# A change to a kernel

A Trainium2 kernel in raw Bass. Each change is traced through the code before it is run; then its result is given, and at the end why.

## The inputs

From the reference program:

~~~python
kernel_name = 'mk_adaln_d2_jaxref_r8_42ce68'
~~~

The reference program's inputs, by name, type and shape:

~~~text
L0_attn_x: float32 [2, 1024, 128]
L0_attn_W_rvk: float32 [384, 128]
L0_attn_W_out: float32 [128, 128]
L0_attn_time_decay: float32 [128]
L0_attn_time_first: float32 [128]
L0_ffn_Wr: float32 [128, 8]
L0_ffn_br: float32 [8]
L0_ffn_W1: float32 [8, 128, 512]
L0_ffn_b1: float32 [8, 512]
L0_ffn_W2: float32 [8, 512, 128]
L0_ffn_b2: float32 [8, 128]
L0_c: float32 [2, 128]
L0_wmod: float32 [128, 768]
L1_attn_time_maa_x: float32 [1, 1, 128]
L1_attn_time_maa_w: float32 [1, 1, 128]
L1_attn_time_maa_k: float32 [1, 1, 128]
L1_attn_time_maa_v: float32 [1, 1, 128]
L1_attn_time_maa_r: float32 [1, 1, 128]
L1_attn_time_maa_g: float32 [1, 1, 128]
L1_attn_maa_w1: float32 [128, 160]
L1_attn_maa_w2: float32 [5, 32, 128]
L1_attn_time_decay: float32 [1, 1, 128]
L1_attn_td_w1: float32 [128, 64]
L1_attn_td_w2: float32 [64, 128]
L1_attn_u: float32 [16, 8]
L1_attn_Wr: float32 [128, 128]
L1_attn_Wk: float32 [128, 128]
L1_attn_Wv: float32 [128, 128]
L1_attn_Wg: float32 [128, 128]
L1_attn_Wo: float32 [128, 128]
L1_attn_ln_g: float32 [128]
L1_attn_ln_b: float32 [128]
L1_ffn_W1: float32 [8, 512, 128]
L1_ffn_W2: float32 [8, 128, 512]
L1_ffn_Wr: float32 [8, 128]
L1_c: float32 [2, 128]
L1_wmod: float32 [128, 768]
~~~

## The kernel

This version passes the check below. Parts that the changes do not touch are left out, as marked.

~~~python
from contextlib import ExitStack
import numpy as np
import concourse.bass as bass
from concourse import mybir
F32 = mybir.dt.float32
F32R = mybir.dt.float32r
I32 = mybir.dt.int32
ALU = mybir.AluOpType
ACT = mybir.ActivationFunctionType
AX_X = mybir.AxisListType.X
P = 128
NB = 2
T = 1024
# ... lines 14 to 16 left out
BPB = T // BLK
NT = T // P
NE = 8
FH = 512
NC = FH // P
HALVES = 2 * NB
# ... lines 23 to 30 stand in the diff
EMIX = 32
EDEC = 64
# ... lines 33 to 44 left out
KVR_PAIR = ((0, 1, 3), (2, 0, 1))
TABLE = ("gelu_and_others", "silu_and_others")
EXP = ("natural_log_exp_and_others", "exp_and_others")
LOG = "natural_log_exp_and_others"
TANH = ("exp_and_others", "gelu_and_others", "silu_and_others", "sigmoid_and_others")
# ... lines 50 to 74 stand in the diff
    for _ in parts:
        pass
def merged(order, **streams):
    for parts in streams.values():
        next(parts, None)
    for item in order.split():
        for _ in range(int(item[1:] or 1)):
            next(streams[item[0]], None)
    for parts in streams.values():
        run(parts)
def woven(*stages):
    due = [[next(parts), parts] for parts in stages]
    while due:
        first = min(due, key=lambda d: d[0])
        yield first[0]
        first[0] = next(first[1], None)
# ... lines 91 to 95 left out
def program(nc, x_d, wrvk_d, wout0_d, cols_d, wmod_d, wp_d, b1_d, b2_d, br_d, wr_d,
            maaw1_d, maaw2_d, tdw1_d, tdw2_d, wproj_d, const_d, out_d, gate_d):
    h_rows = [nc.dram_tensor(f"h_rows{h}", (T, P), F32, kind="Internal").ap() for h in range(HALVES)]
    y_rows = [nc.dram_tensor(f"y_rows{h}", (TOPK * T, P), F32, kind="Internal").ap() for h in range(HALVES)]
    with ExitStack() as ctx:
        def sb(name, shape, dt=F32):
            return ctx.enter_context(nc.sbuf_tensor(name, shape, dt))
        def sem(name):
            return ctx.enter_context(nc.semaphore(name))
        x = sb("x", [P, N])
        H = sb("H", [P, NB, T + 1])
        w_ring = sb("w_ring", [P, WR, 2 * FH])
        xg = sb("xg", [P, XG, P])
# ... lines 109 to 122 left out
        cond = sb("cond", [P, 2 * NB])
        one_c = sb("one_c", [P, 2, 2, NB])
# ... lines 125 to 131 stand in the diff
        maaw2 = sb("maaw2", [P, P])
        maaw2g = sb("maaw2g", [EMIX, P])
# ... lines 134 to 137 left out
        ident = consts[:, 9, :]
# ... lines 139 to 146 left out
        pidx = sb("pidx", [P, 1])
# ... lines 148 to 157 left out
        mine = sb("mine", [P, TOPK, NT, NE])
        spot = sb("spot", [P, 4, TOPK * NT])
        over = sb("over", [P, NQ, NE])
        who = sb("who", [P, 2, NQ])
        inblk = sb("inblk", [P, TOPK * NT, 2, NQ])
        ohq = sb("ohq", [P, TOPK * NT, NQ])
        skip = sb("skip", [P, NQ])
        expert = sb("expert", [P, 2, NQ], I32)
        dest = sb("dest", [P, 2, NQ], I32)
# ... lines 167 to 173 stand in the diff
        def blk(ap, i):
            return ap[:, i * BLK:(i + 1) * BLK]
        def view(width):
            a = arena[:, at[0]:at[0] + width]
            at[0] += width
# ... lines 179 to 181 left out
        ln_end = at[0]
        A0 = []
# ... lines 184 to 187 left out
        at[0] = ln_end
        late = {k: view(T) for k in ("xx", "mixA", "mixB", "td1", "xf0", "xf1")}
        inrow = [arena[:, 2 * T * b:2 * T * (b + 1)].rearrange("p (i j) -> p i j", j=P) for b in range(NB)]
        yt = view(TOPK * T).rearrange("p (k t n) -> p k t n", k=TOPK, n=P)
# ... lines 192 to 200 left out
        PP = ctx.enter_context(nc.psum_tensor("PP", [P, 8, BLK], F32))
        def per_batch(name):
            return [sem(f"{name}{b}") for b in range(NB)]
        s_x = [sem(f"x_loaded{i}") for i in range(NBLK)]
        s_cols, s_small, s_mod_in = sem("cols_loaded"), sem("small_loaded"), sem("mod_loaded")
        s_a0w, s_a1w = sem("attn0_weights_loaded"), sem("attn1_weights_loaded")
        s_const, s_set = sem("consts_loaded"), sem("constants_set")
        s_silu, s_modps, s_mod = sem("cond_silu"), sem("mod_products"), sem("mod_ready")
        s_chain = sem("dve_chain")
        s_mean, s_xc, s_sq = per_batch("ln_mean"), per_batch("ln_centred"), per_batch("ln_squared")
        s_var, s_dg, s_rs = per_batch("ln_var"), per_batch("ln_inverse_on_diagonal"), per_batch("ln_inverse_spread")
        s_h = per_batch("ln_h")
# ... lines 213 to 219 stand in the diff
        s_logit, s_lev, s_lexp = sem("logits"), sem("logits_shifted"), sem("logits_exp")
        s_hps, s_htok, s_hrow = sem("h_turned"), sem("h_turned_copied"), sem("h_rows_stored")
        s_taken, s_rank, s_expert = sem("experts_taken"), sem("ranks_counted"), sem("block_experts")
        s_inrow, s_inv, s_idx = sem("slots_spread"), sem("slots_inverted"), sem("slot_indices")
        s_b1q, s_b2q = sem("block_bias1"), sem("block_bias2")
        s_w = [sem(f"expert_loaded{p}") for p in range(WR)]
        s_xg = [sem(f"rows_gathered{p}") for p in range(XG)]
# ... lines 227 to 233 stand in the diff
        s_ruk, s_q, s_y0 = sem("attn1_ruk"), sem("attn1_q"), sem("attn1_y0")
        s_vsp, s_vb, s_kv = sem("attn1_v_split"), sem("attn1_v_spread"), sem("attn1_kv")
        s_S, s_prod, s_yps, s_y = sem("attn1_state"), sem("attn1_r_state"), sem("attn1_y_added"), sem("attn1_y")
        s_gm, s_gc, s_gs, s_gv = sem("gn_mean"), sem("gn_centred"), sem("gn_squared"), sem("gn_var")
        s_ge, s_gr = sem("gn_inverse_expanded"), sem("gn_inverse_spread")
        s_yn, s_out1, s_done = sem("attn1_gated"), sem("attn1_out"), sem("out_stored")
        def h_blk(i):
            b, o = i // BPB, (i % BPB) * BLK
            return H[:, b, 1 + o:1 + o + BLK]
        def ln_bank(l, b, i):
# ... lines 244 to 249 stand in the diff
            return PP[:, 2 * i:2 * i + 2, :].rearrange("p a n -> p (a n)")
        block = ctx.enter_context(nc.Block())
        def job_bank(b, idx, i):
            return PP[:, (6 if b == 0 else 2 * (idx % 2)) + i, :]
        JOBS = [("mixA", "act"), ("mixB", "act"), ("Mw", "dve"), ("Mk", "dve"), ("td1", "act"), ("Mv", "dve"),
                ("k", "act"), ("td2", "act"), ("Mr", "dve"), ("v", "act"), ("Mg", "dve"), ("r", "act"), ("g", "act")]
        NACT = sum(r == "act" for _, r in JOBS)
        NDVE = len(JOBS) - NACT
        def read_count(b, idx, i):
            who = JOBS[idx][1]
            before = sum(r == who for _, r in JOBS[:idx])
            jobs = NACT if who == "act" else NDVE
            return (s_mxa if who == "act" else s_mxd), BPB * (jobs * b + before) + i + 1
# ... lines 263 to 271 stand in the diff
            for i in range(BPB):
                sp.dma_start(blk(x, i), blk(x_d, i)).then_inc(s_x[i], 16)
            sp.dma_start(H[:, :, 1:1 + 6 * P], wmod_d).then_inc(s_mod_in, 16)
            for i in range(BPB, NBLK):
                sp.dma_start(blk(x, i), blk(x_d, i)).then_inc(s_x[i], 16)
# ... lines 277 to 283 stand in the diff
            sp.dma_start(consts[:], const_d[:, HK:, :]).then_inc(s_const, 16)
            sp.dma_start(maaw1[:], maaw1_d).then_inc(s_a1w, 16)
            sp.dma_start(maaw2[:], maaw2_d[0:P, :]).then_inc(s_a1w, 16)
            sp.dma_start(maaw2g[:], maaw2_d[P:P + EMIX, :]).then_inc(s_a1w, 16)
            sp.dma_start(tdw1[:], tdw1_d).then_inc(s_a1w, 16)
            sp.dma_start(tdw2[:], tdw2_d).then_inc(s_a1w, 16)
            sp.dma_start(wproj[:], wproj_d).then_inc(s_a1w, 16)
            def load_w(h, q):
                n = NQ * h + q
                if n >= WR:
                    sp.wait_ge(s_p2, n - WR + 1)
                e = sp.value_load(expert[0:1, h % 2, q:q + 1], min_val=0, max_val=2 * NE - 1)
                sp.dma_start(w_ring[:, n % WR, :], wp_d[bass.ds(e, 1)].rearrange("o p n -> p (o n)")).then_inc(s_w[n % WR], 16)
            def first_w(h):
                sp.wait_ge(s_expert, h + 1)
                for q in range(WR):
                    load_w(h, q)
            def rows_of_tokens(h):
                for p in range(YR):
# ... lines 303 to 310 stand in the diff
                    load_w(h, q)
                if h == 0:
                    first_w(h + 1)
                rows_of_tokens(h)
                if h in (1, 2):
                    first_w(h + 1)
            for i in range(NBLK):
                sp.wait_ge(s_xup[i // BPB], 3 * BPB + i % BPB + 1)
                sp.dma_start(blk(out_d, i), blk(x, i)).then_inc(s_done, 16)
            sp.wait_ge(s_done, 16 * NBLK)
        @block.gpsimd
# ... lines 322 to 327 stand in the diff
            pool.iota(tile0[:], [[0, NE], [1, NT]], 0, 0, allow_small_or_imprecise_dtypes=True).then_inc(s_set, 1)
            pool.iota(fills[:], [[P, NT]], 0, 0, allow_small_or_imprecise_dtypes=True).then_inc(s_set, 1)
            pool.iota(row1[:], [[P, TOPK * NT]], 1, 1, allow_small_or_imprecise_dtypes=True).then_inc(s_set, 1)
            pool.wait_ge(s_const, 32)
            pool.tensor_copy(sel[:], sel_raw).then_inc(s_set, 1)
            pool.tensor_scalar(headmean[:], headones, 1.0 / HK, None, ALU.mult).then_inc(s_set, 1)
            def gather(h, q):
                n = NQ * h + q
                if q == 0:
                    pool.wait_ge(s_idx, h + 1)
                    pool.wait_ge(s_hrow, 16 * (h + 1))
                if n >= XG:
                    pool.wait_ge(s_xt, n - XG + 1)
                pool.indirect_dma_start(xg[:, n % XG, :], None, h_rows[h],
                                        bass.IndirectOffsetOnAxis(source[:, h % 2, q:q + 1], 0)).then_inc(s_xg[n % XG], 16)
# ... lines 343 to 357 left out
            def states(b):
                for i in range(BPB):
                    for j in range(HK):
# ... lines 361 to 363 left out
                        if n % SLOTS == 0:
                            pool.wait_ge(s_mx, BPB * len(JOBS) * (b + 1))
# ... lines 366 to 393 stand in the diff
        def _(act):
            loaded = [None]
            def table(*sets):
                if loaded[0] not in sets:
                    act.preload_act_table_set(sets[0])
                    loaded[0] = sets[0]
            act.wait_ge(s_cols, 16)
            table(TABLE[1])
            act.activation(cond[:], cols[:, C_COND:C_COND + 2 * NB], ACT.Silu).then_inc(s_silu, 1)
            table(*EXP)
            act.activation(wdec[:], cols[:, C_TD0:C_TD0 + 1], ACT.Exp).then_inc(s_silu, 1)
# ... lines 405 to 410 left out
            def attn0(b):
                A = A0[b]
                def leave(n, func=ACT.Copy):
                    act.wait_ge(s_kvr[b], n + 1)
                    act.activation(A["KVR"[n]], pair(KVR_PAIR[b][n]), func).then_inc(s_ev0[b][n], 1)
                yield
# ... lines 417 to 436 stand in the diff
            def route(h):
                yield
                act.wait_ge(s_lev, h + 1)
                table(*EXP)
                act.activation(sm3[:, 1, :, :], sm3[:, 0, :, :], ACT.Exp).then_inc(s_lexp, 1)
                for k in range(2):
# ... lines 443 to 446 left out
                    act.activation(htok[:, 4 * k:4 * k + 4, :].rearrange("p t n -> p (t n)"), rest, ACT.Copy).then_inc(s_htok, 1)
                act.wait_ge(s_htok, 2 * (h + 1))
                act.dma_start(h_rows[h].rearrange("(t p) n -> p t n", p=P), htok[:]).then_inc(s_hrow, 16)
            def turned(h, g):
                n = NG * h + g
                last = in_group(g)[-1]
                act.wait_ge(s_xt, NQ * h + last + 1)
# ... lines 454 to 458 left out
            def hidden(h, q):
# ... lines 460 to 463 left out
                if h < NB:
# ... lines 465 to 467 left out
                    for c in range(NC):
                        part = slice(c * P, (c + 1) * P)
# ... lines 470 to 474 left out
            def weighted(h, q):
# ... lines 476 to 481 left out
                act.activation(ys[:, n % YR, :], PP[:, 2 + n % 2, 0:P], ACT.Copy,
                               scale=slot_gate[:, h % 2, q:q + 1]).then_inc(s_ys, 1)
            def all_turned():
                for h in range(HALVES):
                    for g in range(NG):
                        yield
                        turned(h, g)
# ... lines 489 to 520 left out
            def decay(b):
                yield
                for i in range(BPB):
                    at = blk(A1[b]["dec"], i)
# ... lines 525 to 527 left out
                for i in range(BPB):
                    at = blk(A1[b]["dec"], i)
# ... lines 530 to 542 left out
            def batch(b):
                yield from layer_norm(0, b)
                yield from attn0(b)
                yield from layer_norm(1, b)
                yield from route(b)
                yield from layer_norm(2, b)
                yield from attn1_proj(b)
                yield from decay(b)
                yield from output_gate(b)
                yield from group_norm(b)
                yield from layer_norm(3, b)
                yield from route(NB + b)
            merged(ORDER["ACT"], a=batch(0), b=batch(1), t=all_turned(), h=all_hidden(), w=all_weighted())
        @block.tensor
        def _(pe):
            def modulation():
                yield
                pe.wait_ge(s_silu, 1)
                pe.wait_ge(s_mod_in, 16)
                for l in range(2):
                    for j in range(6):
                        at0 = (l * 6 + j) * NB
                        last = pe.matmul(PP[:, 0, at0:at0 + NB], H[:, l, 1 + j * P:1 + (j + 1) * P],
                                         cond[:, l * NB:(l + 1) * NB], start=True, stop=True)
                last.then_inc(s_modps, 1)
            def layer_norm(l, b):
# ... lines 569 to 585 left out
                for i in range(BPB):
                    pe.wait_ge(s_sq[b], k0 + i + 1)
                    for n in range(BLK // P):
                        last = pe.matmul(ln_bank(l, b, i)[:, n:n + 1], blk(sq[b], i)[:, n * P:(n + 1) * P],
# ... lines 590 to 595 left out
            def attn0(b):
                for n, at0 in enumerate((2 * P, P, 0)):
# ... lines 598 to 602 left out
                    if b and n:
                        pe.wait_ge(s_ev0[0][n - 1], 1)
                    for i in range(BPB):
                        last = pe.matmul(PP[:, 2 * KVR_PAIR[b][n] + i, :], wrvk[:, at0:at0 + P],
                                         h_blk(BPB * b + i), start=True, stop=True)
                    last.then_inc(s_kvr[b], 1)
            def attn0_out(b):
                yield
                pe.wait_ge(s_wkv[b], 1)
                if b == 0:
                    pe.wait_ge(s_ev0[b][2], 1)
                else:
                    pe.wait_ge(s_h[0], 2 * BPB)
                for i in range(BPB):
                    pe.matmul(side(i), wout0[:], blk(A0[b]["p"], i), start=True, stop=True).then_inc(s_out0[b], 1)
            def route(h):
                F, b = h // NB, h % NB
                yield
# ... lines 621 to 627 stand in the diff
                    pe.wait_ge(s_idx, 1)
                if h == NB:
                    pe.wait_ge(s_h[1], 3 * BPB)
                if h == NB + 1:
                    pe.wait_ge(s_idx, h)
                for n in range(NT):
                    last = pe.matmul(rest[:, n * NE:(n + 1) * NE], H[:, b, 1 + n * P:1 + (n + 1) * P], wr[:, F, :],
                                     start=True, stop=True)
                last.then_inc(s_logit, 1)
                for k in range(2):
# ... lines 638 to 642 left out
                    for n in range(4):
                        at = 1 + (4 * k + n) * P
                        last = pe.transpose(rest[:, n * P:(n + 1) * P], H[:, b, at:at + P], ident)
# ... lines 646 to 653 left out
                for k in range(2):
                    yield
                    pe.wait_ge(s_inrow, 2 * h + k + 1)
                    for n in range(NT):
                        i = NT * k + n
                        last = pe.matmul(rest[:, 0:2 * NQ], inrow[b][:, i, :], inblk[:, i].rearrange("p a q -> p (a q)"),
                                         start=(i == 0), stop=(i == TOPK * NT - 1))
                last.then_inc(s_inv, 1)
            def turned(h, g):
                n = NG * h + g
                if n:
                    pe.wait_ge(s_xs, n)
# ... lines 666 to 680 stand in the diff
                last.then_inc(s_p1, 1)
            def stage2(h, q):
                n = NQ * h + q
                if n >= 2:
                    pe.wait_ge(s_ys, n - 1)
                ps = PP[:, 2 + n % 2, 0:P]
# ... lines 687 to 693 stand in the diff
                                     start=(c == 0 and h >= NB), stop=(c == NC - 1))
                last.then_inc(s_p2, 1)
            def all_turned():
                for h in range(HALVES):
                    for g in range(NG):
                        yield
                        if h == 0 and g == 0:
                            pe.wait_ge(s_ev0[1][0], 1)
                        if h == NB and g == 0:
                            pe.wait_ge(s_h[1], 3 * BPB)
                        turned(h, g)
            def all_first():
                for h in range(HALVES):
                    for q in range(NQ):
                        yield
                        if h == 0 and q == 0:
                            pe.wait_ge(s_ev0[1][1], 1)
                        if h == NB and q == 0:
                            pe.wait_ge(s_mxa, BPB * NB * NACT)
                            pe.wait_ge(s_mxd, BPB * NB * NDVE)
                        stage1(h, q)
            def all_second():
                for h in range(HALVES):
                    for q in range(NQ):
                        yield
                        if h == 0 and q == 0:
# ... lines 720 to 738 stand in the diff
                    for i in range(BPB):
                        yield
                        if idx > b:
                            pe.wait_ge(*read_count(b, idx - 1 - b, i))
                        rows = P
                        if name in ("mixA", "mixB"):
                            pe.wait_ge(s_xmx, BPB * b + i + 1)
                            lhs, rows = (maaw1[:, 0:P], P) if name == "mixA" else (maaw1[:, P:5 * EMIX], EMIX)
                            src = y0[b]
                        elif name[0] == "M":
# ... lines 749 to 755 left out
                        elif name == "td1":
                            pe.wait_ge(s_xf, BPB * 5 * b + i + 1)
                            lhs, src, rows = tdw1[:], xf[b][0], EDEC
# ... lines 759 to 766 left out
            def attn1_state(b):
# ... lines 768 to 794 left out
                def sums(i):
                    for j in range(HK):
                        yield (ST_BLOCK * i + ST_GATHER + j)
                        gather(i, j)
# ... lines 799 to 803 left out
            def group_norm(b):
# ... lines 805 to 811 left out
                for i in range(BPB):
                    pe.wait_ge(s_gs, BPB * b + i + 1)
                    for n in range(BLK // P):
                        last = pe.matmul(side(i)[:, n * heads:(n + 1) * heads], blk(yy[b], i)[:, n * P:(n + 1) * P],
# ... lines 816 to 818 left out
                for i in range(BPB):
                    pe.wait_ge(s_ge, BPB * b + i + 1)
                    for n in range(BLK // P):
                        last = pe.matmul(side(i)[:, n * P:(n + 1) * P], blk(yy[b], i)[:, n * P:(n + 1) * P], ident,
                                         start=True, stop=True)
                    last.then_inc(s_gr, 1)
                yield
                for i in range(BPB):
                    pe.wait_ge(s_yn, BPB * b + i + 1)
                    pe.matmul(side(i), wproj[:, 4, :], blk(y0[b], i), start=True, stop=True).then_inc(s_out1, 1)
            def batch(b):
                yield from layer_norm(0, b)
                yield from attn0(b)
                yield from attn0_out(b)
                yield from layer_norm(1, b)
                yield from route(b)
                yield from finish(b)
                yield from layer_norm(2, b)
                yield from attn1_proj(b)
                yield from attn1_state(b)
# ... lines 839 to 846 stand in the diff
            def link(ins):
                chain[0] += 1
                ins.then_inc(s_chain, 1)
                dve.wait_ge(s_chain, chain[0])
            def col(c):
                return cols[:, c:c + 1]
            def modulation():
                yield
                dve.wait_ge(s_modps, 1)
                link(dve.tensor_copy(mod[:].rearrange("p l j b -> p (l j b)"), PP[:, 0, 0:2 * 6 * NB]))
                for l in range(2):
                    sc, ga = mod[:, l, 1:6:3, :], mod[:, l, 2:6:3, :]
                    dve.tensor_scalar(one_c[:, l], sc, 1.0, None, ALU.add).then_inc(s_mod, 1)
                    link(dve.tensor_scalar(gate_sgn[:, l], ga, 0.0, 2.0, ALU.is_ge, ALU.mult))
                    link(dve.tensor_scalar(gate_sgn[:, l], gate_sgn[:, l], -1.0, None, ALU.add))
                    link(dve.tensor_tensor(gate_abs[:, l], gate_sgn[:, l], ga, ALU.mult))
                    dve.scalar_tensor_tensor(gate[:, l], gate_abs[:, l], GATE_FLOOR, gate_sgn[:, l], ALU.max,
                                             ALU.mult).then_inc(s_mod, 1)
                dve.wait_ge(s_silu, 2)
                link(dve.tensor_scalar(wdec[:], wdec[:], -1.0, None, ALU.mult))
# ... lines 867 to 873 stand in the diff
                v, y, w = at
                link(dve.tensor_scalar(y.bitcast(I32), v.bitcast(I32), -0.5, ROOT_START, ALU.mult, ALU.add))
# ... lines 876 to 879 left out
            def layer_norm(l, b):
# ... lines 881 to 883 left out
                for i in range(BPB):
                    dve.wait_ge(s_mean[b], k0 + i + 1)
                    dve.tensor_tensor(blk(xc[b], i), blk(x, BPB * b + i), ln_bank(l, b, i), ALU.subtract).then_inc(s_xc[b], 1)
# ... lines 887 to 893 left out
                for i in range(BPB):
                    dve.tensor_tensor(blk(sq[b], i).rearrange("p (t n) -> p t n", n=P),
                                      ident.unsqueeze(1).broadcast_to([P, BLK // P, P]),
                                      ln_rs[:, 1, i, :].unsqueeze(2).broadcast_to([P, BLK // P, P]),
                                      ALU.mult).then_inc(s_dg[b], 1)
                for i in range(BPB):
# ... lines 900 to 904 left out
                                                  ln_bank(l, b, i), ALU.mult, ALU.mult))
                    dve.tensor_scalar(h_blk(k), blk(xc[b], i), mod[:, L, 3 * half, b:b + 1], None, ALU.add).then_inc(s_h[b], 1)
# ... lines 907 to 913 stand in the diff
                prev = A["pp"][:, 0:T]
                dve.wait_ge(s_ev0[b][0], 1)
                dve.tensor_tensor_scan(A["pp"][:, 1:T + 1], wdec[:, 0:1].broadcast_to([P, T]), A["K"], NEG_BIG,
                                       ALU.add, ALU.max).then_inc(s_pp[b], 1)
# ... lines 918 to 971 stand in the diff
                    k = BPB * b + i
                    dve.wait_ge(s_out0[b], i + 1)
                    dve.scalar_tensor_tensor(blk(x, k), side(i), gate[:, 0, 0, b:b + 1], blk(x, k),
                                             ALU.mult, ALU.add).then_inc(s_xup[b], 1)
            def over_experts(k):
                return small[:, k, :].unsqueeze(2).broadcast_to([P, NT, NE])
            def route(h):
                F, b, p = h // NB, h % NB, h % 2
                logits = rest[:, 0:NT * NE].rearrange("p (t e) -> p t e", e=NE)
# ... lines 981 to 1013 left out
                count = rest[:, NE * NT:NE * NT + NE]
# ... lines 1015 to 1034 left out
                dve.tensor_tensor(ohq[:], upto[:, 0:NQ].unsqueeze(1).broadcast_to([P, TOPK * NT, NQ]),
                                  spot[:, 2].unsqueeze(2).broadcast_to([P, TOPK * NT, NQ]), ALU.is_equal)
                half = TOPK * NT // 2
                link(dve.tensor_tensor(inrow[b][:, 0:half], upto[:].unsqueeze(1).broadcast_to([P, half, P]),
                                       spot[:, 3, 0:half].unsqueeze(2).broadcast_to([P, half, P]), ALU.is_equal))
                dve.tensor_tensor(inblk[:, :, 0, :], ohq[:], row1[:].unsqueeze(2).broadcast_to([P, TOPK * NT, NQ]), ALU.mult)
                gates = small[:, 9:9 + TOPK, :].rearrange("p k t -> p (k t)")
                dve.tensor_tensor(inblk[:, :, 1, :], ohq[:], gates.unsqueeze(2).broadcast_to([P, TOPK * NT, NQ]),
                                  ALU.mult).then_inc(s_inrow, 1)
                dve.tensor_tensor(inrow[b][:, half:], upto[:].unsqueeze(1).broadcast_to([P, half, P]),
                                  spot[:, 3, half:].unsqueeze(2).broadcast_to([P, half, P]), ALU.is_equal).then_inc(s_inrow, 1)
# ... lines 1046 to 1052 stand in the diff
                                           b1[:].rearrange("p (e c) -> p c e", c=NC).unsqueeze(1).broadcast_to([P, NQ, NC, NE]),
                                           ALU.mult))
# ... lines 1055 to 1057 left out
                dve.tensor_copy(slot_gate[:, p, :], rest[:, NQ:2 * NQ])
                link(dve.tensor_scalar(skip[:], rest[:, 0:NQ], 0.0, NOWHERE, ALU.is_equal, ALU.mult))
                link(dve.scalar_tensor_tensor(dest[:, p, :], rest[:, 0:NQ], -1.0, skip[:], ALU.add, ALU.add))
                dve.tensor_scalar(source[:, p, :], dest[:, p, :], T - 1, None, ALU.bitwise_and).then_inc(s_idx, 1)
            def finish(h):
# ... lines 1063 to 1071 stand in the diff
                    h = h_blk(BPB * b + i)
                    hprev = H[:, b, i * BLK:(i + 1) * BLK]
                    dve.wait_ge(s_h[b], BPB * 3)
                    link(dve.tensor_tensor(blk(xx[b], i), hprev, h, ALU.subtract))
# ... lines 1076 to 1078 left out
                for idx, (name, reader) in enumerate(JOBS):
                    if reader != "dve":
                        continue
                    for i in range(BPB):
                        yield
                        at = blk(xf[b][f % 2], i)
# ... lines 1085 to 1092 left out
            def attn1_state(b):
                A = A1[b]
# ... lines 1095 to 1099 left out
                    dve.tensor_tensor(kv[n % 2], blk(A["K"], i), side(0), ALU.mult).then_inc(s_kv, 1)
# ... lines 1101 to 1116 left out
                    dve.tensor_tensor(blk(y0[b], i), blk(A["V"], i), side(0), ALU.mult).then_inc(s_y0, 1)
# ... lines 1118 to 1139 left out
                    dve.scalar_tensor_tensor(blk(yy[b], i), blk(A["R"], i), col(C_U1), blk(A["K"], i), ALU.mult,
                                             ALU.mult).then_inc(s_ruk, 1)
# ... lines 1142 to 1146 left out
                dve.tensor_copy(v_hi[:], A["V"]).then_inc(s_vsp, 1)
                dve.wait_ge(s_vsp, 2 * b + 1)
                dve.tensor_tensor(v_lo[:], A["V"], v_hi[:].bitcast(F32), ALU.subtract).then_inc(s_vsp, 1)
                yield from woven(chained(states(i) for i in range(BPB)), takes())
            def group_norm(b):
# ... lines 1152 to 1174 left out
                for i in range(BPB):
                    k = BPB * b + i
                    dve.wait_ge(s_out1, k + 1)
                    dve.scalar_tensor_tensor(blk(x, k), side(i), gate[:, 1, 0, b:b + 1], blk(x, k),
                                             ALU.mult, ALU.add).then_inc(s_xup[b], 1)
            def batch(b):
                if b == 0:
                    yield from routing_constants()
                yield from layer_norm(0, b)
# ... lines 1184 to 1190 stand in the diff
                yield from finish(b)
                yield from layer_norm(2, b)
                yield from attn1_proj(b)
                yield from attn1_state(b)
# ... lines 1195 to 1202 stand in the diff
    from concourse.bass_utils import run_bass_kernel_spmd as _run
    I = {k: np.asarray(v) for k, v in inputs.items()}
# ... lines 1205 to 1216 left out
    def expert_pack(w1, w2):
        w2 = w2.reshape(NE, NC, P, P).transpose(0, 2, 1, 3).reshape(NE, P, FH)
        return np.concatenate([w1, w2], axis=2)
    rows = np.arange(P)
# ... lines 1221 to 1261 left out
~~~

## The check

Each version is built for the chip and then run in the instruction-level simulator with its race detector on. The run must end, and the outputs must be finite and agree with the reference within bounds. A version can fail by a data race, a semaphore race, a deadlock, NaN or inf, wrong values, a read of memory that it has not written, or a refusal by the build. The simulator fills memory that was never written with NaN and refuses most reads of bytes that still belong to an earlier tile.

## Change 1, to the kernel above

~~~diff
--- before.py
+++ after.py
@@ -23,8 +23,9 @@
 TOPK = 2
 NQ = (TOPK * T + NE * (P - 1)) // P
 GRP = 4
-NG = (NQ + GRP - 1) // GRP
-XG, WR, YR, HID = 8, 6, 4, 2
+FIRST = (0, 1) + tuple(range(GRP, NQ, GRP))
+NG = len(FIRST)
+XG, WR, YR, HID = 8, 6, 8, 2
 NOWHERE = float(1 << 20)
 ROUND = 12582912.0
 HK = 8
@@ -50,25 +51,24 @@
 SIGMOID = "sigmoid_and_others"
 ORDER = {
     "POOL":
-        "a4 b4 g15 s2 g5 s g s g2 s6 g s g3 s g s2 g3 s g s2 g2 s g2 s g s2 g3 s g s2 g2 s g s g s2 g s11 a4 "
-        "s a s a4 s a s a3 s a3 s2 g16 s g b s b g b s b2 g b g b2 s g3 b s b s b3 s b3 s16 g11 s2 g2 s2 g2 s "
-        "g2 s2 g s2 g2 s2 g2 s g s11",
+        "g7 s g4 s g4 s g s g4 s2 g3 s4 g3 s2 g s2 g2 s3 g2 s2 g s2 g2 s2 g2 s2 g2 s g s2 g2 s g4 s g s6 a2 s "
+        "a2 s a4 s a s a2 s a3 s a2 s4 g12 s g2 b2 s b2 s b2 g b2 s g2 b s b g b g b2 s b g b2 s g s g2 s15 "
+        "g7 s g s g s g2 s2 g s g s2 g2 s2 g s g s g3 s2 g s2 g2 s7",
     "ACT":
-        "a b a2 b2 a6 b3 a b2 a3 t h t h b w2 h t h w2 h2 b2 w2 b h t h w2 h2 w h w2 t h2 w h w2 h t h w h w2 "
-        "h2 w t h w h w2 h t h w h w2 h2 w t h w h w2 h w h a w t h w h2 w2 h t h a w2 a3 h a3 w a4 h a7 t w "
-        "h2 w2 h2 w2 h2 w2 h w h2 w2 a2 b a2 b a b17 t2 h w h w h w t h w h w h w h w t h2 w2 b h w h t w h2 "
-        "w2 h2 w b t w h w h2 w2 h2 w b2 w h b w h2 w2 t h2 w2 t h2 w2 h t w h2 w2 h2 w2 t h2 w2 h w t h2 w2 "
-        "h w t h2 w2 h2 w2 h w h2 w2 h w",
+        "a b a2 b a2 b a4 b4 a b2 a3 t h t w h b w t h2 w2 t h2 b2 w2 b h t h w2 h2 w2 h t h w2 h2 w2 h t h w "
+        "h w2 h2 w2 t h2 w2 h t h w2 t h2 w2 h t h w h w2 h w a h w t h2 w2 h2 w a w a17 t h2 w2 h2 w2 t h w "
+        "h2 w2 h w h2 w a w h2 w2 a b2 a2 b a b16 t2 h t w h w h w t h w h w h w h w t h w b h w h2 w2 t h2 "
+        "w2 b h w h t h w2 h2 w b2 w h b w h2 w2 h2 w2 t h t w h w h w t h2 w2 h w h2 w2 t h2 w2 h w h w t h2 "
+        "w2 h2 w2 t h2 w2 h2 w2 t h2 w2 h w",
     "PE":
-        "a m a b2 a b a3 b3 a10 t f b t f b s2 b t f2 s b s t f2 b s b s b f2 s b s t f2 s f s b2 s f2 t s f "
-        "s2 f2 s t f s2 f2 s f s t f s2 f2 s t f s2 f2 s f s t f s2 f a s a f a s f a s t f2 a s2 f2 s a s a6 "
-        "t a f a5 s a6 f a8 s f2 a2 s a s a f a f a3 s a4 s a8 f a f s a2 s a3 f a3 s a2 f2 a2 s a s a2 b a b "
-        "a2 b a b a b a b a b a b4 a b3 a2 b18 t b t f t b s b f b s b2 f b2 s b3 f b3 s b2 t b4 f b s f b2 s "
-        "b2 f b4 s b2 f2 b2 s b s b t f b s f2 s t f b s2 f2 b s b s f b s f2 s b s f2 b s b s f b f s f b s2 "
-        "b2 a2 t f2 s2 t f2 s2 f t s f2 s2 f2 s2 t f2 s2 f s t f2 s2 f t s f2 s2 f2 s2 f s f2 s2 f s b2",
+        "a m a b2 a b a3 b3 a10 t f t s b f b s b t f2 s b s t f2 b s b s b t f2 b s2 t f2 s2 b2 f2 s t s f2 "
+        "s2 f2 s t f s2 f2 s2 f2 t s2 f2 s t s f2 s2 f t f s f s a s f a s a t f a s f2 t a s2 f2 s a s a26 "
+        "f2 a t s a s a f a f s a4 s a4 f a4 s a4 f a f s a2 s a4 f a4 s a f2 a2 s a s a f2 s2 a3 b a b a b3 "
+        "a b a b a b4 a b3 a2 b18 t b t f t s b f b s b t f b4 s b4 f b4 s b4 f b s t b2 f b5 s b3 f b s f b2 "
+        "s b t f b s f2 s2 b f2 s b s b t f b s f2 s b s f2 b s b s f b f s f s b s f2 s2 b2 e t e f t s f s "
+        "f s t f2 s2 f s f2 s2 t f2 s2 f s f s t f2 s2 f2 s2 t f2 s2 f2 s2 t f2 s2 f s b2",
     "DVE":
-        "a2 m b a b a2 b2 a9 b a b a b2 a b a2 b2 a b a5 b15 a44 b a2 b a2 b a b a2 b3 a b a b a2 b2 a b45 a2 "
-        "b2",
+        "a2 m b a b a2 b2 a9 b a b a b a b a2 b a b a5 b14 a49 b a b2 a b a2 b5 a b a b a2 b2 a b45 e4 b4",
 }
 ST_BLOCK, ST_SPREAD, ST_OUTER, ST_GATHER, ST_TAKE = HK + 2, 2, 3, 5, HK + 6
 def run(parts):
@@ -125,7 +125,7 @@
         gate = sb("gate", [P, 2, 2, NB])
         wdec = sb("wdec", [P, 1])
         b1 = sb("b1", [P, NE * NC])
-        b2 = sb("b2", [NE, P])
+        b2 = sb("b2", [P, P])
         br = sb("br", [P, NE])
         wr = sb("wr", [P, 2, NE])
         maaw1 = sb("maaw1", [P, 5 * EMIX])
@@ -167,7 +167,7 @@
         source = sb("source", [P, 2, NQ], I32)
         slot_gate = sb("slot_gate", [P, 2, NQ])
         b1q = sb("b1q", [P, 2, NQ, NC])
-        b2q = sb("b2q", [NE, 2, NQ])
+        b2q = sb("b2q", [P, 2, NQ])
         b1x = sb("b1x", [P, NQ, NC, NE])
         arena = sb("arena", [P, 26 * T + 8])
         at = [0]
@@ -213,7 +213,8 @@
         s_xup = per_batch("x_updated")
         s_kvr = per_batch("attn0_products")
         s_ev0 = list(zip(per_batch("attn0_k_evacuated"), per_batch("attn0_v_evacuated"), per_batch("attn0_r_evacuated")))
-        s_pp, s_arg, s_argp = per_batch("attn0_running_max"), per_batch("attn0_exp_args"), per_batch("attn0_pool_args")
+        s_pp, s_arg = per_batch("attn0_running_max"), per_batch("attn0_exp_args")
+        s_aa, s_bb = per_batch("attn0_numerator_scan"), per_batch("attn0_denominator_scan")
         s_exp, s_e2v = per_batch("attn0_exps"), per_batch("attn0_weighted_values")
         s_den, s_ln, s_rden = per_batch("attn0_denominator"), per_batch("attn0_log"), per_batch("attn0_denominator_inverse")
         s_wkv, s_out0 = per_batch("attn0_wkv"), per_batch("attn0_out")
@@ -227,7 +228,8 @@
         s_xt, s_xs = sem("rows_turned"), sem("rows_turned_copied")
         s_p1, s_hid, s_p2, s_ys = sem("first_products"), sem("hidden"), sem("second_products"), sem("rows_weighted")
         s_sc = [sem(f"rows_scattered{p}") for p in range(YR)]
-        s_yt, s_fin = sem("rows_of_tokens"), sem("token_sums")
+        s_yt = [sem(f"rows_of_tokens{k}") for k in range(BPB)]
+        s_sum, s_fin = sem("token_sums"), sem("token_sums_turned")
         s_mx, s_mxa, s_mxd = sem("attn1_proj_products"), sem("attn1_act_read"), sem("attn1_dve_read")
         s_xmx, s_xf = sem("attn1_mixed_input"), sem("attn1_mix_ready")
         s_wexp, s_dec, s_G = sem("attn1_decay_rate"), sem("attn1_decay"), sem("attn1_output_gate")
@@ -244,6 +246,8 @@
             return PP[:, (4 if (l, b) in ((0, 1), (2, 1)) else 6) + i, :]
         def side(i):
             return PP[:, 6 + i, :]
+        def sums(h, k):
+            return side(k) if h >= NB else rest
         turn = PP[:, 4, :]
         rest = PP[:, 5, :]
         def pair(i):
@@ -263,9 +267,9 @@
         def job(name):
             return [n for n, _ in JOBS].index(name)
         def group(q):
-            return q // GRP
+            return sum(q >= first for first in FIRST) - 1
         def in_group(g):
-            return range(GRP * g, min(GRP * (g + 1), NQ))
+            return range(FIRST[g], (FIRST + (NQ,))[g + 1])
         @block.sync
         def _(sp):
             sp.dma_start(cols[:], cols_d).then_inc(s_cols, 16)
@@ -277,7 +281,8 @@
             sp.dma_start(wrvk[:], wrvk_d).then_inc(s_a0w, 16)
             sp.dma_start(wout0[:], wout0_d).then_inc(s_a0w, 16)
             sp.dma_start(b1[:], b1_d).then_inc(s_small, 16)
-            sp.dma_start(b2[:], b2_d).then_inc(s_small, 16)
+            sp.wait_ge(s_set, 3)
+            sp.dma_start(b2[0:NE, :], b2_d).then_inc(s_small, 16)
             sp.dma_start(br[:], br_d.partition_broadcast(P)).then_inc(s_small, 16)
             sp.dma_start(wr[:], wr_d).then_inc(s_small, 16)
             sp.dma_start(sel_raw, const_d[:, 0:HK, :]).then_inc(s_const, 16)
@@ -303,8 +308,11 @@
                     sp.wait_ge(s_sc[p], 16 * ((NQ * (h + 1) - 1 - p) // YR + 1))
                 if h:
                     sp.wait_ge(s_fin, BPB * h)
-                sp.dma_start(yt.rearrange("p k t n -> p (k t) n"),
-                             y_rows[h].rearrange("(a p) n -> p a n", p=P)).then_inc(s_yt, 16)
+                rows = y_rows[h].rearrange("(r t p) n -> p r t n", r=TOPK, p=P)
+                for k in range(BPB):
+                    part = slice(4 * k, 4 * k + 4)
+                    for r in range(TOPK):
+                        sp.dma_start(yt[:, r, part, :], rows[:, r, part, :]).then_inc(s_yt[k], 16)
             first_w(0)
             for h in range(HALVES):
                 for q in range(WR, NQ):
@@ -322,6 +330,7 @@
         def _(pool):
             pool.memset(jmean[:], 1.0 / P).then_inc(s_set, 1)
             pool.memset(ones[:], 1.0).then_inc(s_set, 1)
+            pool.memset(b2[:], 0.0).then_inc(s_set, 1)
             pool.memset(H[:, :, 0:1], 0.0).then_inc(s_set, 1)
             pool.iota(upto[:], [[1, P]], 0, 0, allow_small_or_imprecise_dtypes=True).then_inc(s_set, 1)
             pool.iota(pidx[:], [[0, 1]], 0, 1, allow_small_or_imprecise_dtypes=True).then_inc(s_set, 1)
@@ -366,28 +375,7 @@
                         if n >= 3:
                             pool.wait_ge(s_yps, n - 2)
                         pool.tensor_tensor(prod[n % 3], blk(A1[b]["R"], i), S[n % 2][:, 0:BLK], ALU.mult).then_inc(s_prod, 1)
-            def attn0_args(b):
-                A = A0[b]
-                yield
-                pool.wait_ge(s_ev0[b][0], 1)
-                pool.wait_ge(s_pp[b], 1)
-                pool.tensor_tensor(A["dE2"], A["K"], A["pp"][:, 1:T + 1], ALU.subtract).then_inc(s_argp[b], 1)
-                yield
-                pool.wait_ge(s_arg[b], 2)
-                pool.tensor_tensor(A["d1"], A["pp"][:, 0:T], A["p"], ALU.subtract).then_inc(s_argp[b], 1)
-            def attn0_values(b):
-                A = A0[b]
-                yield
-                pool.wait_ge(s_exp[b], 2)
-                pool.wait_ge(s_ev0[b][1], 1)
-                pool.wait_ge(s_arg[b], 3)
-                pool.tensor_tensor(A["K"], A["dE2"], A["V"], ALU.mult).then_inc(s_e2v[b], 1)
-                yield
-                pool.wait_ge(s_exp[b], 4)
-                pool.tensor_tensor(A["p"], A["d2"], A["V"], ALU.mult).then_inc(s_e2v[b], 1)
             def batch(b):
-                yield from attn0_args(b)
-                yield from attn0_values(b)
                 yield from states(b)
             merged(ORDER["POOL"], a=batch(0), b=batch(1), g=gathers(), s=scatters())
         @block.scalar
@@ -417,20 +405,20 @@
                 leave(0)
                 yield
                 leave(1)
-                for name, (count, value) in (("dE1", (s_arg, 1)), ("dE2", (s_argp, 1)), ("d2", (s_arg, 3)), ("d1", (s_argp, 2))):
+                for name, (count, value) in (("dE1", (s_arg, 1)), ("dE2", (s_arg, 2)), ("d2", (s_arg, 4)), ("d1", (s_arg, 5))):
                     yield
                     act.wait_ge(count[b], value)
                     table(*EXP)
                     act.activation(A[name], A[name], ACT.Exp).then_inc(s_exp[b], 1)
-                if b == 0:
-                    d, first = A["pp"][:, 0:T], A["dE2"]
-                    yield
-                    act.wait_ge(s_den[b], 1)
-                    act.wait_ge(s_e2v[b], 1)
-                    table(LOG)
-                    act.activation(first, d, ACT.Ln).then_inc(s_ln[b], 1)
-                    act.wait_ge(s_ln[b], 1)
-                    act.activation(first, first, ACT.Exp, scale=-1.0).then_inc(s_rden[b], 1)
+                d, first = A["pp"][:, 0:T], A["dE2"]
+                yield
+                act.wait_ge(s_den[b], 1)
+                act.wait_ge(s_bb[b], 1)
+                act.wait_ge(s_e2v[b], 1)
+                table(LOG)
+                act.activation(first, d, ACT.Ln).then_inc(s_ln[b], 1)
+                act.wait_ge(s_ln[b], 1)
+                act.activation(first, first, ACT.Exp, scale=-1.0).then_inc(s_rden[b], 1)
                 yield
                 table(SIGMOID)
                 leave(2, ACT.Sigmoid)
@@ -621,7 +609,7 @@
                 pe.wait_ge(s_h[b], BPB * (2 * F + 2))
                 pe.wait_ge(s_small, 16 * 4)
                 pe.wait_ge(s_const, 32)
-                pe.wait_ge(s_set, 10)
+                pe.wait_ge(s_set, 11)
                 if h == 0:
                     pe.wait_ge(s_ev0[1][0], 1)
                 if h == 1:
@@ -666,15 +654,16 @@
                 for q in in_group(g):
                     m = NQ * h + q
                     pe.wait_ge(s_xg[m % XG], 16 * (m // XG + 1))
-                    pe.transpose(turn[:, (q % GRP) * P:(q % GRP + 1) * P], xg[:, m % XG, :], ident).then_inc(s_xt, 1)
+                    o = (q - FIRST[g]) * P
+                    pe.transpose(turn[:, o:o + P], xg[:, m % XG, :], ident).then_inc(s_xt, 1)
             def stage1(h, q):
                 n = NQ * h + q
                 pe.wait_ge(s_w[n % WR], 16 * (n // WR + 1))
-                if q % GRP == 0:
+                if q in FIRST:
                     pe.wait_ge(s_xs, NG * h + group(q) + 1)
                 if n >= 2:
                     pe.wait_ge(s_hid, NC * (n - 1))
-                g, o = NG * h + group(q), (q % GRP) * P
+                g, o = NG * h + group(q), (q - FIRST[group(q)]) * P
                 for c in range(NC):
                     last = pe.matmul(PP[:, n % 2, c * P:(c + 1) * P], w_ring[:, n % WR, c * P:(c + 1) * P],
                                      xs[:, g % 2, o:o + P], start=True, stop=True)
@@ -687,7 +676,7 @@
                 if h < NB:
                     if q == 0:
                         pe.wait_ge(s_b2q, h + 1)
-                    pe.matmul(ps, b2q[:, h % 2, q:q + 1].broadcast_to([NE, P]), b2[:], start=True, stop=False)
+                    pe.matmul(ps, b2q[:, h % 2, q:q + 1].broadcast_to([P, P]), b2[:], start=True, stop=False)
                 for c in range(NC):
                     pe.wait_ge(s_hid, NC * n + c + 1)
                     last = pe.matmul(ps, hid[:, n % HID, c * P:(c + 1) * P], w_ring[:, n % WR, FH + c * P:FH + (c + 1) * P],
@@ -720,19 +709,22 @@
                             pe.wait_ge(s_ev0[1][2], 1)
                         stage2(h, q)
             def finish(h):
+                b = h % NB
                 for k in range(BPB):
                     yield
-                    pe.wait_ge(s_yt, 16 * (h + 1))
-                    if k == 0:
-                        pe.wait_ge(s_idx, NB * (h // NB) + 2 if h != 1 else 2)
-                        if h % NB:
-                            pe.wait_ge(s_xup[0], BPB * (2 * (h // NB) + 2))
+                    pe.wait_ge(s_sum, BPB * h + k + 1)
+                    if h >= NB:
+                        pe.wait_ge(s_h[1], 4 * BPB)
+                        if b:
+                            pe.wait_ge(s_xup[0], 4 * BPB)
+                    elif k == 0:
+                        pe.wait_ge(s_idx, 2)
+                        if b:
+                            pe.wait_ge(s_xup[0], 2 * BPB)
                     else:
-                        pe.wait_ge(s_xup[h % NB], BPB * (2 * (h // NB) + 1) + k)
+                        pe.wait_ge(s_xup[b], BPB + k)
                     for n in range(BLK // P):
-                        for r in range(TOPK):
-                            last = pe.matmul(rest[:, n * P:(n + 1) * P], yt[:, r, 4 * k + n, :], ident,
-                                             start=(r == 0), stop=(r == TOPK - 1))
+                        last = pe.transpose(sums(h, k)[:, n * P:(n + 1) * P], yt[:, 0, 4 * k + n, :], ident)
                     last.then_inc(s_fin, 1)
             def attn1_proj(b):
                 for idx, (name, reader) in enumerate(JOBS):
@@ -839,8 +831,10 @@
                 yield from group_norm(b)
                 yield from layer_norm(3, b)
                 yield from route(NB + b)
-                yield from finish(NB + b)
-            merged(ORDER["PE"], a=batch(0), b=batch(1), m=modulation(), t=all_turned(), f=all_first(), s=all_second())
+                if b:
+                    yield from finish(NB + b)
+            merged(ORDER["PE"], a=batch(0), b=batch(1), m=modulation(), t=all_turned(), f=all_first(), s=all_second(),
+                   e=finish(NB))
         @block.vector
         def _(dve):
             chain = [0]
@@ -867,7 +861,7 @@
                 dve.wait_ge(s_mod, 4)
             def routing_constants():
                 yield
-                dve.wait_ge(s_set, 8)
+                dve.wait_ge(s_set, 9)
                 dve.tensor_scalar(earlier[:], upto[:], pidx[:, 0:1], None, ALU.is_gt)
                 link(dve.tensor_scalar(tile0[:], tile0[:], 0.0, None, ALU.is_gt))
             def inverse_root(at):
@@ -907,7 +901,7 @@
             def attn0_exponents(b):
                 A = A0[b]
                 yield
-                dve.wait_ge(s_set, 10)
+                dve.wait_ge(s_set, 11)
                 dve.memset(A["pp"][:, 0:1], NEG_BIG)
                 dve.memset(A["aa"][:, 0:1], 0.0)
                 link(dve.memset(A["bb"][:, 0:1], 0.0))
@@ -918,54 +912,51 @@
                 dve.wait_ge(s_pp[b], 1)
                 dve.scalar_tensor_tensor(A["dE1"], prev, wdec[:, 0:1], A["pp"][:, 1:T + 1], ALU.add,
                                          ALU.subtract).then_inc(s_arg[b], 1)
+                dve.tensor_tensor(A["dE2"], A["K"], A["pp"][:, 1:T + 1], ALU.subtract).then_inc(s_arg[b], 1)
                 yield
                 dve.scalar_tensor_tensor(A["p"], A["K"], col(C_U0), prev, ALU.add, ALU.max).then_inc(s_arg[b], 1)
-                dve.wait_ge(s_arg[b], 2)
+                dve.wait_ge(s_arg[b], 3)
                 dve.scalar_tensor_tensor(A["d2"], A["K"], col(C_U0), A["p"], ALU.add, ALU.subtract).then_inc(s_arg[b], 1)
+                dve.tensor_tensor(A["d1"], prev, A["p"], ALU.subtract).then_inc(s_arg[b], 1)
             def attn0_denominator(b):
                 A = A0[b]
                 yield
                 dve.wait_ge(s_exp[b], 2)
-                link(dve.tensor_tensor_scan(A["bb"][:, 1:T + 1], A["dE1"], A["dE2"], 0.0, ALU.mult, ALU.add))
+                dve.tensor_tensor_scan(A["bb"][:, 1:T + 1], A["dE1"], A["dE2"], 0.0, ALU.mult, ALU.add).then_inc(s_bb[b], 1)
+                dve.wait_ge(s_ev0[b][1], 1)
+                dve.wait_ge(s_arg[b], 5)
+                dve.tensor_tensor(A["K"], A["dE2"], A["V"], ALU.mult).then_inc(s_e2v[b], 1)
                 yield
                 den = A["pp"][:, 0:T]
                 dve.wait_ge(s_exp[b], 4)
+                dve.wait_ge(s_bb[b], 1)
                 link(dve.tensor_tensor(den, A["d1"], A["bb"][:, 0:T], ALU.mult))
                 dve.tensor_tensor(den, den, A["d2"], ALU.add).then_inc(s_den[b], 1)
                 yield
                 dve.wait_ge(s_e2v[b], 1)
-                link(dve.tensor_tensor_scan(A["aa"][:, 1:T + 1], A["dE1"], A["K"], 0.0, ALU.mult, ALU.add))
+                dve.tensor_tensor_scan(A["aa"][:, 1:T + 1], A["dE1"], A["K"], 0.0, ALU.mult, ALU.add).then_inc(s_aa[b], 1)
             def attn0_numerator(b):
                 A = A0[b]
                 yield
+                dve.wait_ge(s_ev0[b][1], 1)
+                dve.wait_ge(s_exp[b], 4)
+                dve.tensor_tensor(A["p"], A["d2"], A["V"], ALU.mult).then_inc(s_e2v[b], 1)
+                dve.wait_ge(s_aa[b], 1)
                 link(dve.tensor_tensor(A["d1"], A["d1"], A["aa"][:, 0:T], ALU.mult))
                 yield
                 dve.wait_ge(s_e2v[b], 2)
                 link(dve.tensor_tensor(A["d1"], A["d1"], A["p"], ALU.add))
-            def attn0_quotient0():
-                A = A0[0]
+            def attn0_quotient(b):
+                A = A0[b]
                 den = A["pp"][:, 0:T]
                 yield
-                dve.wait_ge(s_rden[0], 1)
+                dve.wait_ge(s_rden[b], 1)
                 link(dve.tensor_tensor(den, den, A["dE2"], ALU.mult))
                 link(dve.scalar_tensor_tensor(den, den, -2.0, A["dE2"], ALU.add, ALU.mult))
                 yield
                 link(dve.tensor_tensor(A["d1"], A["d1"], den, ALU.mult))
-                dve.wait_ge(s_ev0[0][2], 1)
-                dve.scalar_tensor_tensor(A["p"], A["d1"], -1.0, A["R"], ALU.mult, ALU.mult).then_inc(s_wkv[0], 1)
-            def attn0_quotient1():
-                A = A0[1]
-                den = A["pp"][:, 0:T]
-                for c in range(4):
-                    yield
-                    if c == 0:
-                        dve.wait_ge(s_den[1], 1)
-                    part = slice(c * T // 4, (c + 1) * T // 4)
-                    link(dve.reciprocal(den[:, part], den[:, part]))
-                yield
-                link(dve.tensor_tensor(A["d1"], A["d1"], den, ALU.mult))
-                dve.wait_ge(s_ev0[1][2], 1)
-                dve.tensor_tensor(A["p"], A["d1"], A["R"], ALU.mult).then_inc(s_wkv[1], 1)
+                dve.wait_ge(s_ev0[b][2], 1)
+                dve.scalar_tensor_tensor(A["p"], A["d1"], -1.0, A["R"], ALU.mult, ALU.mult).then_inc(s_wkv[b], 1)
             def attn0_add(b):
                 yield
                 for i in range(BPB):
@@ -1046,7 +1037,7 @@
                 if F == 0:
                     yield
                     dve.wait_ge(s_small, 16 * 4)
-                    dve.tensor_scalar(b2q[:, p, :], who[0:NE, 1, :], pidx[0:NE, 0:1], None, ALU.is_equal).then_inc(s_b2q, 1)
+                    dve.tensor_scalar(b2q[:, p, :], who[:, 1, :], pidx[:, 0:1], None, ALU.is_equal).then_inc(s_b2q, 1)
                     link(dve.tensor_tensor(over[:], upto[:, 0:NE].unsqueeze(1).broadcast_to([P, NQ, NE]),
                                            who[:, 1, :].unsqueeze(2).broadcast_to([P, NQ, NE]), ALU.is_equal))
                     link(dve.tensor_tensor(b1x[:], over[:].unsqueeze(2).broadcast_to([P, NQ, NC, NE]),
@@ -1063,9 +1054,14 @@
                 F, b = h // NB, h % NB
                 for k in range(BPB):
                     yield
+                    part = slice(4 * k, 4 * k + 4)
+                    dve.wait_ge(s_yt[k], 16 * TOPK * (h + 1))
+                    dve.tensor_tensor(yt[:, 0, part, :], yt[:, 0, part, :], yt[:, 1, part, :], ALU.add).then_inc(s_sum, 1)
+                for k in range(BPB):
+                    yield
                     dve.wait_ge(s_fin, BPB * h + k + 1)
                     at = blk(x, BPB * b + k)
-                    dve.scalar_tensor_tensor(at, rest, gate[:, F, 1, b:b + 1], at, ALU.mult, ALU.add).then_inc(s_xup[b], 1)
+                    dve.scalar_tensor_tensor(at, sums(h, k), gate[:, F, 1, b:b + 1], at, ALU.mult, ALU.add).then_inc(s_xup[b], 1)
             def attn1_proj(b):
                 for i in range(BPB):
                     yield
@@ -1184,7 +1180,7 @@
                 yield from attn0_exponents(b)
                 yield from attn0_denominator(b)
                 yield from attn0_numerator(b)
-                yield from attn0_quotient1() if b else attn0_quotient0()
+                yield from attn0_quotient(b)
                 yield from attn0_add(b)
                 yield from layer_norm(1, b)
                 yield from route(b)
@@ -1195,8 +1191,9 @@
                 yield from group_norm(b)
                 yield from layer_norm(3, b)
                 yield from route(NB + b)
-                yield from finish(NB + b)
-            merged(ORDER["DVE"], a=batch(0), b=batch(1), m=modulation())
+                if b:
+                    yield from finish(NB + b)
+            merged(ORDER["DVE"], a=batch(0), b=batch(1), m=modulation(), e=finish(NB))
 def kernel(**inputs):
     import concourse.bacc as _bacc
     from concourse import mybir as _mybir
~~~

### Trace

**1. Inventory, in diff order.**
- Constants: `FIRST`, `NG = len(FIRST)`, `YR` 4 to 8 (`ys` ring, `s_sc` list).
- `ORDER`: new interleavings and a stream `e`.
- `b2` and `b2q` go to 128 partitions.
- Semaphores: `s_argp` goes; `s_aa`, `s_bb`, `s_sum` and a list `s_yt` come.
- `sums(h, k)`: banks 6/7 for h >= 2, otherwise bank 5.
- `group` and `in_group` follow `FIRST`.
- SP waits `s_set` 3 before loading `b2`, and `yt` loads as four DMAs.
- Pool gains a `b2` memset and loses the attn0 work.
- ACT: new argument counts, and Ln/Exp for both batches.
- PE: `s_set` 11, offsets from `FIRST`, K=128 bias matmul, `finish` with transposes.
- DVE: attn0 arithmetic, one quotient form, sums in `finish`, `finish(NB)` as stream `e`.

**2. Groups.** NQ = 3064 // 128 = 23. `FIRST` = 0, 1, 4, 8, 12, 16, 20, so NG = 7. Groups are {0}, {1,2,3}, {4..7}, ..., {20,21,22}. `group(0)`=0, `group(3)`=1, `group(22)`=6. The widest offset is (7-4)*128 = 384, so four blocks still fit bank 4. `if q in FIRST` waits for the matching `s_xs`. The ACT copy body after the `s_xt` wait is left out; its printed part uses `in_group(g)[-1]`.

**3. `s_set`.** Pool now increments: jmean 1, ones 2, b2 3, H column 4, upto 5, pidx 6, tile0 7, fills 8, row1 9, sel 10, headmean 11. The waits 9 and 11 replace 8 and 10. Could SP's new wait for 3 form a cycle? Pool waits on nothing before its third instruction, and its `s_const` wait comes after the iotas. No cycle. The DMA into `b2[0:NE]` starts after the memset has completed.

**4. K=128 bias.** `b2q` compares `who[:, 1, :]` with `pidx` on all partitions. The next instruction already reads `who` on all P rows, so they are written. Rows 8..127 of `b2` are zero, so any finite match adds nothing. PE waits `s_b2q`, behind DVE's `s_small` 64. Each parity of `b2q` is written once, for h = 0 and 1.

**5. DVE exponents.** Counts are dE1 1, dE2 2, p 3, d2 4, d1 5. d2 and d1 read `p` after `wait_ge(s_arg[b], 3)`. ACT waits 1, 2, 4, 5 for dE1, dE2, d2, d1; these match. Same-engine read-after-write needs a semaphore, and one is there.

**6. Removed Pool waits.** `K` is overwritten by dE2*V after `s_exp` 2, `s_ev0[b][1]` and `s_arg` 5, so dE2, p and d2 have finished reading it. `den` overwrites `pp` after `s_arg` 5 and `s_bb` 1; the last `pp` readers are counts 1 to 5. `aa` waits `s_e2v` 1. `A["p"]` is rewritten after `s_exp` 4, with `s_arg` 5 already waited. `d1 *= aa` follows `s_aa`, and the add follows `s_e2v` 2.

**7. ACT inverse for b=1.** `first` is `dE2`, which the bb scan and the K product read. ACT waits `s_bb` and `s_e2v` 1, which closes that. Does `R` alias `dE2` in batch 1? The A0 layout is left out, but `leave(2)` carries no wait of its own against dE2 readers, and batch 0 uses both together. Signs: y = exp(-ln d), (dy-2)y is about -1/d, and the final -1.0 restores the sign.

**8. `yt` loads.** `(r t p)` with r=2, p=128 gives t=8; part 0..3 or 4..7. Each `s_yt[k]` takes 2 x 16 per h, and DVE waits 32(h+1), the full count. Can h+1 overwrite early? SP waits `s_fin` 2h. PE raises `s_fin` after transposes that follow `s_sum`, which follows both `yt` reads. Next-round increments cannot meet an earlier wait.

**9. `finish` for h = 0, 1.** Bank 5: k=0 waits `s_idx` 2, and for b=1 `s_xup[0]` 4. k=1 waits `s_xup[b]` 3, after the read of k=0. `s_sum` 1..4 match 2h+k+1.

**10. `finish` for h = 2, 3.** Banks 6 and 7 were last used by `layer_norm(3, 1)`. `s_h[1]` reaches 8 after its last bank read, and PE waits 8. For h=3 it also waits `s_xup[0]` 8: attn0 2, finish(0) 2, out1 2, finish(2) 2. Exactly the last read of finish(2).

**11. Could stream `e` deadlock?** PE's first `e` needs DVE's sums, which need all 69 blocks of h = 0..2 scattered. Counting `s` in the PE string: 12 after its first line, 34 after the second, 46 after the third, 53 after the fourth, then 69 just before `b2 e`. All of h=2 is issued. SP issues the `yt` loads of h=2 before `first_w(3)`. The `t` between the two `e` needs `s_idx` 4.

**12. DVE counts.** Before `a49`: a = 2+1+2+9+1+1+1+2+1+5 = 25, as in the old string. b = 1+1+2+1+1+1+1+1+1+14 = 24 against the old 27; the quotient lost three yields, so both end at the same place. Afterwards a = 58 (old 56, plus two sum yields), b = 58 then 4. So `e4` runs after route(3), and `b4` is exactly finish(3). `s_sum` and `s_fin` keep the order 0, 1, 2, 3.

**13. `turned` run-ahead.** PE's t5 (n=4) waits `s_xs` 4. If that copy reuses `xs[1]`, it needs group 1, q up to 3; six `f` are already issued. t8 is issued after f16, covering group 4. t10 comes after f23. No cycle here.

**14. Pool and rings.** The first `g7` runs without an `s_xt` wait. Gather 14 waits `s_xt` 7, inside group {4..7}, whose gathers are issued. `YR` = 8 gives ACT more slack. SP's scatter count for p=7, h=0 is (22-7)//8+1 = 2 (n=7, 15), correct. The scatter body is left out. `ys` grows by 2 KiB if sized by `YR`; the total cannot be formed.

**15. Weighing.** No printed line shows a fault. The riskiest new access is the finish(2) write of banks 6/7 from its own stream, closed by `pe.wait_ge(s_h[1], 4 * BPB)`; next is the in-place `yt` sum, closed by `s_sum` and `s_fin`. Residual risk is in the omitted ACT copy and scatter lines and the hand-ordered streams. The forecast is a pass.

Verdict before the run: it passes the check (chance of passing: 84 in 100).

### Result

The version passed the check. It also gave the right result on a Trainium2 chip.

## Why change 1 passed

A near version deadlocked:

~~~text
DeadlockException: Deadlock detected!
simulate(): machine quiescent with 11 timeline(s) still parked — deadlock:
  Core 0: DVE waits for an instruction of its own.
  Core 0: DVE is stuck at I-5879 (EventSemaphore, just before kernel.py:883): mod_ready (Sem113) is 0 and must be >= 4. DVE I-7179 (TensorScalarPtr, kernel.py:838) would add 1, but comes 737 instructions after this wait, on the same engine; 3 more instructions would add to it.
  Core 0: ACT is stuck at I-2368 (Activation, kernel.py:388): attn0_products0 (Sem131) is 0 and must be >= 1. PE I-3375 (Matmult, kernel.py:579) would add 1, but comes 2 instructions after I-3373, where PE is stuck; 2 more instructions would add to it.
[cut]
~~~

From that version to this one:

~~~diff
--- before.py
+++ after.py
@@ -51,8 +51,23 @@
 SIGMOID = "sigmoid_and_others"
 ORDER = {
-    "PE": "",
-    "ACT": "",
-    "POOL": "",
-    "DVE": "",
+    "POOL":
+        "g7 s g4 s g4 s g s g4 s2 g3 s4 g3 s2 g s2 g2 s3 g2 s2 g s2 g2 s2 g2 s2 g2 s g s2 g2 s g4 s g s6 a2 s "
+        "a2 s a4 s a s a2 s a3 s a2 s4 g12 s g2 b2 s b2 s b2 g b2 s g2 b s b g b g b2 s b g b2 s g s g2 s15 "
+        "g7 s g s g s g2 s2 g s g s2 g2 s2 g s g s g3 s2 g s2 g2 s7",
+    "ACT":
+        "a b a2 b a2 b a4 b4 a b2 a3 t h t w h b w t h2 w2 t h2 b2 w2 b h t h w2 h2 w2 h t h w2 h2 w2 h t h w "
+        "h w2 h2 w2 t h2 w2 h t h w2 t h2 w2 h t h w h w2 h w a h w t h2 w2 h2 w a w a17 t h2 w2 h2 w2 t h w "
+        "h2 w2 h w h2 w a w h2 w2 a b2 a2 b a b16 t2 h t w h w h w t h w h w h w h w t h w b h w h2 w2 t h2 "
+        "w2 b h w h t h w2 h2 w b2 w h b w h2 w2 h2 w2 t h t w h w h w t h2 w2 h w h2 w2 t h2 w2 h w h w t h2 "
+        "w2 h2 w2 t h2 w2 h2 w2 t h2 w2 h w",
+    "PE":
+        "a m a b2 a b a3 b3 a10 t f t s b f b s b t f2 s b s t f2 b s b s b t f2 b s2 t f2 s2 b2 f2 s t s f2 "
+        "s2 f2 s t f s2 f2 s2 f2 t s2 f2 s t s f2 s2 f t f s f s a s f a s a t f a s f2 t a s2 f2 s a s a26 "
+        "f2 a t s a s a f a f s a4 s a4 f a4 s a4 f a f s a2 s a4 f a4 s a f2 a2 s a s a f2 s2 a3 b a b a b3 "
+        "a b a b a b4 a b3 a2 b18 t b t f t s b f b s b t f b4 s b4 f b4 s b4 f b s t b2 f b5 s b3 f b s f b2 "
+        "s b t f b s f2 s2 b f2 s b s b t f b s f2 s b s f2 b s b s f b f s f s b s f2 s2 b2 e t e f t s f s "
+        "f s t f2 s2 f s f2 s2 t f2 s2 f s f s t f2 s2 f2 s2 t f2 s2 f2 s2 t f2 s2 f s b2",
+    "DVE":
+        "a2 m b a b a2 b2 a9 b a b a b a b a2 b a b a5 b14 a49 b a b2 a b a2 b5 a b a b a2 b2 a b45 e4 b4",
 }
 ST_BLOCK, ST_SPREAD, ST_OUTER, ST_GATHER, ST_TAKE = HK + 2, 2, 3, 5, HK + 6
~~~

Every `ORDER` string is an issue order for one engine queue, so it must place each producer before the waits that need it. `merged` primes every stream with `next(parts, None)`, follows the string, then drains the rest in argument order. With empty strings, `merged(ORDER["DVE"], a=batch(0), b=batch(1), m=modulation(), e=finish(NB))` emits all of a, then b, and only then modulation.

The message shows this: DVE waits for `mod_ready` to reach 4 while the first of the four increments "comes 737 instructions after this wait, on the same engine". These are the two increments per `l` in `modulation`. The blocked wait is likely in `layer_norm`, whose left-out lines precede the reads of `mod`. ACT, waiting for `attn0_products0`, is behind PE; the cut message does not show PE's own wait.

In the passing version the DVE string opens `a2 m b a`, and PE's opens `a m a`. One `m` emits the whole `modulation`, which has one `yield`, before DVE reaches the blocked wait. The deciding rule, that an engine stopped at a wait cannot reach its own later increment, comes from the code and the message. The new `e4`, after 82 steps of b (58 of them since `a49`) and before `b4`, likewise keeps finish(2) ahead of finish(3).

The trace in hindsight. The forecast was right. Steps 11 to 13 decided it by recounting the strings; the counts 12, 34, 46, 53, 69 for `s`, and 25, 24, 58, 58 for DVE, hold. The place of `m`, which the near run shows to be vital, was never examined. Step 6 is false in "the last `pp` readers are counts 1 to 5": the readers are 1, 2, 3 and 5, since count 4 (`d2`) reads `K` and `p`; the conclusion stands. Step 7 rested on the left-out A0 layout, step 13 on the left-out ACT copy, step 14 on the scatter body and the space total. The pass settles those doubts in the simulator, and the right chip result supports them there.

To carry over. When hand-written issue orders for several streams on one queue change, check for each wait that every same-engine increment it needs is emitted earlier, one-time setup streams included, and what order the drain after the string gives.
